# A change to a kernel

A Trainium2 kernel in raw Bass for eight cores. Each change is traced through the code before it is run; then its result is given, and at the end why.

## The inputs

From the reference program:

~~~python
kernel_name = 'mk_macaron_d1_jaxref_r4_82e7c3'
_drawn_inputs = setup_inputs
def setup_inputs(seed: int=0):
    np.random.seed(seed)
    _w = jnp.asarray
    def _L0_attn_setup():
        import jax, jax.numpy as jnp
        import numpy as np
        B, L, E, H = (1, 1024, 256, 16)
        D = E // H
        EPS = 1e-06
        key = jax.random.key(seed)
        k1, k2, k3 = jax.random.split(key, 3)
        x = jax.random.normal(k1, (B, L, E), dtype=jnp.float32)
        qkv_w = jax.random.normal(k2, (E, 3 * E), dtype=jnp.float32) / np.sqrt(E)
        qkv_b = jnp.zeros((3 * E,), dtype=jnp.float32)
        out_w = jax.random.normal(k3, (E, E), dtype=jnp.float32) / np.sqrt(E)
        out_b = jnp.zeros((E,), dtype=jnp.float32)
        return {'x': x, 'qkv_w': qkv_w, 'qkv_b': qkv_b, 'out_w': out_w, 'out_b': out_b}
    _L0_attn_in = _L0_attn_setup()
    def _L0_ffn_setup():
        import jax, jax.numpy as jnp
        import numpy as np
        DIM = 256
        HIDDEN = 768
        SCALE = 1.0 / 127.0
        def _dequant(w_int, dtype):
            return w_int.astype(dtype) * jnp.asarray(SCALE, dtype)
        key = jax.random.key(seed)
        k_x, k_g, k_u, k_d = jax.random.split(key, 4)
        x = jax.random.normal(k_x, (4, 512, DIM), dtype=jnp.float32)
        w_gate = jax.random.randint(k_g, (HIDDEN, DIM), -127, 128, dtype=jnp.int32)
        w_up = jax.random.randint(k_u, (HIDDEN, DIM), -127, 128, dtype=jnp.int32)
        w_down = jax.random.randint(k_d, (DIM, HIDDEN), -127, 128, dtype=jnp.int32)
        return {'x': x, 'w_gate': w_gate, 'w_up': w_up, 'w_down': w_down}
    _L0_ffn_in = _L0_ffn_setup()
    _d = {'L0_attn_x': _L0_attn_in['x'], 'L0_attn_qkv_w': _L0_attn_in['qkv_w'], 'L0_attn_qkv_b': _L0_attn_in['qkv_b'], 'L0_attn_out_w': _L0_attn_in['out_w'], 'L0_attn_out_b': _L0_attn_in['out_b'], 'L0_ffn_w_gate': _L0_ffn_in['w_gate'], 'L0_ffn_w_up': _L0_ffn_in['w_up'], 'L0_ffn_w_down': _L0_ffn_in['w_down']}
    _x0 = _d['L0_attn_x']
    _d['L0_attn_x'] = jax.random.normal(jax.random.fold_in(jax.random.key(seed), 1), (8, 1024, 256), dtype=_x0.dtype)
    del _x0
    return _d
def setup_inputs(seed=0):
    import zlib
    import numpy as np
    out = dict(_drawn_inputs(seed))
    spreads = {'L0_attn_qkv_b': (0.0, 2.0), 'L0_attn_out_b': (0.0, 2.0)}
    factors = {'L0_attn_qkv_w': 24.792, 'L0_attn_out_w': 8.0}
    for name, (base, spread) in spreads.items():
        noise = np.random.default_rng([zlib.crc32(name.encode()), seed]).standard_normal(out[name].shape)
        drawn = base * np.exp(spread * noise) if base else spread * noise
        out[name] = jnp.asarray(drawn.astype(out[name].dtype))
    for name, factor in factors.items():
        out[name] = (out[name] * factor).astype(out[name].dtype)
    return out
~~~

## The kernel

This version passes the check below. Parts that the changes do not touch are left out, as marked.

~~~python
from contextlib import ExitStack
import concourse.bass as bass
from concourse import mybir
FP32 = mybir.dt.float32
FP16 = mybir.dt.float16
I32 = mybir.dt.int32
ALU = mybir.AluOpType
ACT = mybir.ActivationFunctionType
AX = mybir.AxisListType
CORES = 8
P = 128
L, E, H = 1024, 256, 16
D = E // H
F = 768
HALF = L // 2
T = HALF // P
PAIR = 2 * P
SUB = P // 2
GROUP = 32
KE = E // P
# ... lines 21 to 23 left out
W_SCALE = 1.0 / 127.0
XN_UP = 1024.0
H_UP = 0.5
W_UP = 1024.0
O_UP = 4.0
LIMITS = ((128.0, 0.0), (128.0, 0.0), (128.0, 0.0), (16.0, 2.0 ** -6), (16.0, 2.0 ** -6), (4096.0, 0.0))
NL = len(LIMITS)
GATE, UP = 0, 1
# ... lines 32 to 40 stand in the diff
NS = 2 * KF
PARTS = (slice(0, 2 * P), slice(2 * P, F))
N_LN = 6
N_GU = 2 * NS
N_DN = 8
N_CH = 2 * T
N_SUB = 2 * N_CH
N_PROJ = 8
N_VP = 4
def build(nc, x, w_gate, w_up, w_down, w_qkv, b_cols, b_v, w_out, b_out, out):
    x_t = x.rearrange("(h t p) e -> h p t e", h=2, p=P)
    out_t = out.rearrange("(h t p) e -> h p t e", h=2, p=P)
    with ExitStack() as ctx:
        def sb(name, shape, dt=FP32):
            return ctx.enter_context(nc.sbuf_tensor(name, shape, dt))
        def sem(name):
            return ctx.enter_context(nc.semaphore(name))
        ps = ctx.enter_context(nc.psum_tensor("ps", [P, 8, 512], FP32))
# ... lines 59 to 68 left out
        ident = sb("ident", [P, P])
        iota = sb("iota", [P, P])
        row_ones = sb("row_ones", [P, P])
        in_quad = sb("in_quad", [P, GROUP])
        quad = sb("quad", [P, 1])
# ... lines 74 to 83 stand in the diff
        zero = sb("zero", [P, 1])
        den_eps = sb("den_eps", [P, 1])
        zeros16 = sb("zeros16", [P, 512], FP16)
# ... lines 87 to 94 left out
        hits = sb("hits", [P, 2 * NL])
        ones_col = sb("ones_col", [P, 1])
        needed = sb("needed", [1, 2 * NL])
        within = sb("within", [1, 2 * NL])
# ... lines 99 to 102 left out
        xr = sb("xr", [P, 2, T, E])
# ... lines 104 to 117 left out
        elu_m = sb("elu_m", [P, 2, HALF])
        elu_e = sb("elu_e", [P, 2, HALF])
        elu_r = sb("elu_r", [P, 2, HALF])
        kT = sb("kT", [P, KE, HALF])
        qT = sb("qT", [P, KE, HALF])
        qz = sb("qz", [P, KE, 2, HALF])
        kcum = sb("kcum", [P, 2, KE, HALF])
# ... lines 125 to 136 stand in the diff
        gate_up_loaded = [[sem(f"w_{name}_loaded_{i}") for i in range(2)] for name in ("gate", "up")]
        w_down_loaded = sem("w_down_loaded")
        att_w_loaded = [sem("w_qkv_loaded"), sem("w_out_loaded")]
# ... lines 140 to 145 left out
        index_steps = sem("index_steps")
# ... lines 147 to 149 left out
        check_steps = sem("check_steps")
# ... lines 151 to 168 left out
        silu_done = sem("silu_done")
        h_done = sem("h_done")
# ... lines 171 to 173 left out
        res_done = sem("res_done")
# ... lines 175 to 183 left out
        ktok_done = sem("ktok_done")
        qz_done = sem("qz_done")
        kcum_done = sem("kcum_done")
        z_done = sem("z_done")
        den_done = sem("den_done")
        den_copied = sem("den_copied")
        rden_ready = sem("rden_ready")
# ... lines 191 to 197 stand in the diff
        o_lo_done = sem("o_lo_done")
        op_done = sem("op_done")
        res2_done = sem("res2_done")
# ... lines 201 to 208 left out
        def v_pair(keys, t, f, g):
            return v_tok[keys, t, f * 8 + 2 * g:f * 8 + 2 * g + 2, 0:D]
        def v_padded(keys, t, h):
            flat = v_tok[keys, t].rearrange("p h d -> p (h d)")
            at = 2 * D * h - D * (h % 2)
            return flat[:, at:at + 2 * D]
# ... lines 215 to 250 left out
        def _(pool):
# ... lines 252 to 258 left out
            def pow_rstd(at):
                pool.wait_ge(var_ready, at)
                nc.gpsimd.tensor_tensor(rstd[:, :], var_eps[:, :], minus_half[:, :], ALU.pow).then_inc(rstd_ready, 1)
# ... lines 262 to 273 left out
            def lo_of_h(split, b, steps):
                if split:
                    for n in steps:
                        s = n % NS
                        pool.wait_ge(h_hi_done, b * N_GU + (n + 1))
                        nc.gpsimd.tensor_tensor(hT16[:, s // KF, s % KF, 1, :], h32[:, n % 2, :],
                                                hT16[:, s // KF, s % KF, 0, :], ALU.subtract).then_inc(h_lo_done, 1)
            def lo_of_o(split, b, n):
                if split:
                    tok = slice(n % T * P, n % T * P + P)
                    pool.wait_ge(o_hi_done, b * N_CH + (n + 1))
                    nc.gpsimd.tensor_tensor(oT16[:, :, 1, tok], o32[:, :, tok], oT16[:, :, 0, tok],
                                            ALU.subtract).then_inc(o_lo_done, 1)
            def program(split, b):
# ... lines 288 to 290 left out
                pow_rstd(ln + 2)
                lo_of_h(split, b, range(1, 7))
                pow_rstd(ln + 3)
                lo_of_h(split, b, (7, 8, 9, 10))
                attention_in(b, 0)
                add_b_out(b, 0)
                lo_of_h(split, b, (11,))
                lo_of_o(split, b, 0)
                lo_of_o(split, b, 1)
                pow_rstd(ln + 4)
                lo_of_o(split, b, 2)
                lo_of_o(split, b, 3)
                attention_in(b, 1)
                pow_rstd(ln + 5)
                add_b_out(b, 1)
                lo_of_o(split, b, 4)
                lo_of_h(split, b, (12,))
                lo_of_o(split, b, 5)
                lo_of_h(split, b, (13,))
                lo_of_o(split, b, 6)
                lo_of_o(split, b, 7)
                lo_of_h(split, b, (14, 15))
                pow_rstd(ln + 6)
                lo_of_h(split, b, (16,))
                lo_of_h(split, b, range(18, 2 * NS - 1))
# ... lines 316 to 318 left out
        def _(act):
            def float16_of(j, i):
# ... lines 321 to 323 left out
                nc.scalar.activation(w16[:, :, cols], w[:, :, cols].bitcast(I32), ACT.Copy).then_inc(ready, 1)
            def hi_of_attention_weights():
                for w, w16, loaded in ((wqkv, wqkv16, att_w_loaded[0]), (wo, wo16, att_w_loaded[1])):
                    act.wait_ge(loaded, 16)
                    nc.scalar.activation(w16[:, :, 0, :], w[:, :, :], ACT.Copy, scale=W_UP).then_inc(att_hi_done, 1)
            def copy_xt(split, h, at):
                for i in range(2):
                    tok = slice(i * PAIR, i * PAIR + PAIR)
                    dst = xT16[:, h, :, 0, tok] if split else xT[:, h, :, tok]
                    act.wait_ge(xt_done, 2 * (at - 1) + i + 1)
                    nc.scalar.activation(dst, ps[:, XT_BANK[(at - 1) % N_LN] + i, :].rearrange("p (k n) -> p k n", k=KE),
                                         ACT.Copy).then_inc(xt_copied, 1)
            def gate(split, b, steps):
                for n in steps:
                    s = n % NS
                    act.wait_ge(gate_done, b * N_GU + (n + 1))
                    act.wait_ge(h_done, b * N_GU + (n - 1 + 2))
                    nc.scalar.activation(silu[:, n % 2, :], ps[:, GATE, :], ACT.Silu,
                                         scale=W_SCALE / XN_UP).then_inc(silu_done, 1)
                    if split:
                        act.wait_ge(h_done, b * N_GU + (n + 1 + 2))
                        nc.scalar.activation(hT16[:, s // KF, s % KF, 0, :], h32[:, n % 2, :],
                                             ACT.Copy).then_inc(h_hi_done, 1)
            def elu_parts(split, b, h):
                c_att = 1.0 / (XN_UP * (W_UP if split else 1.0))
                for j in range(4):
# ... lines 350 to 352 left out
                    if j % 2 == 0:
                        nc.scalar.activation(elu_m[:, 0, :], src, ACT.Relu, bias=minus_bqk[:, j:j + 1],
                                             scale=-c_att).then_inc(relu_done, 1)
# ... lines 356 to 360 left out
                    nc.scalar.activation(elu_e[:, j % 2, :], elu_m[:, j % 2, :], ACT.Exp,
                                         scale=c_att if j % 2 else -1.0).then_inc(elu_done, 1)
                for f in range(KE):
                    act.wait_ge(kq_done, b * N_PROJ + (4 * h + f + 1 + 2))
                    nc.scalar.activation(qz[:, f, 0, :], qT[:, f, :], ACT.Copy,
                                         scale=parity[:, 0:1]).then_inc(qz_done, 1)
            def copy_k(b, h):
                for i in range(2):
                    act.wait_ge(kt_done, b * N_VP + (2 * h + i + 1))
# ... lines 370 to 380 stand in the diff
                    act.wait_ge(o_done, b * N_CH + (n + 1))
                    nc.scalar.activation(oT16[:, :, 0, tok], o32[:, :, tok], ACT.Copy).then_inc(o_hi_done, 1)
            def load_table(func):
                nc.scalar.activation(spare_act[:, 0:1], zero[:, 0:1], func)
            def program(split, b):
# ... lines 386 to 395 left out
                copy_xt(split, 0, ln + 3)
                gate(split, b, (9, 10))
                load_table(ACT.Exp)
                elu_parts(split, b, 0)
# ... lines 400 to 417 stand in the diff
                hi_of_o(split, b, 7)
                gate(split, b, (14, 15, 16, 17))
                copy_xt(split, 1, ln + 6)
                gate(split, b, range(18, 2 * NS))
            def program_in_float32(split, b):
                for w in (wg, wu, wd):
                    nc.scalar.activation(w[:, :, :], w[:, :, :].bitcast(I32), ACT.Copy).then_inc(ffn_w_ready, 1)
# ... lines 425 to 432 left out
        def _(dve):
# ... lines 434 to 458 left out
            def ln_apply(src, at):
                dve.wait_ge(rstd_ready, at)
                if at > 1:
                    dve.wait_ge(xt_done, 2 * (at - 1))
                for t in range(T):
                    last = nc.vector.tensor_scalar(xn[:, t, :], src[:, t, :], mean[:, t:t + 1],
                                                   rstd[:, t:t + 1], ALU.subtract, ALU.mult)
                    if t % 2:
                        last.then_inc(xn_ready, 1)
# ... lines 468 to 507 left out
            def v_bank(split, b, h, i):
                c_att = 1.0 / (XN_UP * (W_UP if split else 1.0))
                dve.wait_ge(vp_done, b * N_VP + (2 * h + i + 1))
                for t in (2 * i, 2 * i + 1):
                    last = nc.vector.scalar_tensor_tensor(
# ... lines 513 to 516 left out
                last.then_inc(v_done, 1)
            def scan(b, h):
                for f in range(KE):
# ... lines 520 to 522 left out
                    nc.vector.tensor_tensor_scan(kcum[:, h, f, :], ones[:, :], kT[:, f, :],
                                                 kcum[:, 0, f, HALF - 1:HALF] if h else 0.0,
                                                 ALU.mult, ALU.add).then_inc(kcum_done, 1)
# ... lines 526 to 555 stand in the diff
                    dve.wait_ge(op_done, b * N_VP + (2 * h + i + 1))
                    nc.vector.scalar_tensor_tensor(out=xr[:, h, 2 * i:2 * i + 2, :],
                                                   in0=ps[:, OUT_BANK[h] + i, :].rearrange("p (t e) -> p t e", t=2),
                                                   scalar=1.0 / (O_UP * W_UP) if split else 1.0,
                                                   in1=xb[:, h, 2 * i:2 * i + 2, :],
                                                   op0=ALU.mult, op1=ALU.add).then_inc(res2_done, 1)
            def identity():
                nc.vector.memset(row_ones[:, :], 1.0).then_inc(index_steps, 1)
                for q in range(4):
                    rows = slice(GROUP * q, GROUP * q + GROUP)
                    nc.vector.memset(quad[rows, :], float(GROUP * q))
                    nc.vector.memset(quad_sub[rows, :], float(GROUP * (q % 2)))
                dve.wait_ge(index_steps, 1)
                nc.vector.tensor_tensor_scan(iota[:, :], row_ones[:, :], row_ones[:, :], 0.0,
                                             ALU.mult, ALU.add).then_inc(index_steps, 1)
                dve.wait_ge(index_steps, 2)
                nc.vector.transpose(in_quad[:, :], iota[:, 0:GROUP]).then_inc(index_steps, 1)
                dve.wait_ge(index_steps, 3)
                nc.vector.tensor_tensor(index[:, :], in_quad[:, 0:1], quad[:, :], ALU.add).then_inc(index_steps, 1)
                dve.wait_ge(index_steps, 4)
                nc.vector.tensor_scalar(ident[:, :], iota[:, :], index[:, 0:1], None, ALU.is_equal).then_inc(ident_ready, 1)
            def masks():
                nc.vector.tensor_tensor(index_sub[:, :], in_quad[:, 0:1], quad_sub[:, :], ALU.add)
# ... lines 579 to 595 stand in the diff
                    nc.vector.tensor_scalar(minus_bqk[:, :], bqk[:, :], -1.0, None, ALU.mult)
                nc.vector.tensor_scalar(bqk_up[:, :], bqk[:, :], XN_UP * (W_UP if split else 1.0), None,
                                        ALU.mult).then_inc(bqk_up_ready, 1)
# ... lines 599 to 601 left out
            def hits_of_limits():
                own(limits_ready, 1)
                nc.vector.tensor_tensor(hits[:, 0:NL], absmax[:, :], upper[:, :], ALU.is_le)
# ... lines 605 to 611 stand in the diff
                q_or_k(b, h, 0)
                dve.wait_ge(consts_ready, 2)
                dve.wait_ge(bqk_up_ready, b + 1)
# ... lines 615 to 619 left out
                q_or_k(b, h, 3)
                v_bank(split, b, h, 1)
# ... lines 622 to 628 stand in the diff
            nc.vector.memset(ones_col[:, :], 1.0)
            nc.vector.memset(needed[:, 0:NL], float(P))
            nc.vector.memset(needed[:, NL:2 * NL], 1.0)
# ... lines 632 to 637 left out
            def program(split, b):
                ln = b * N_LN
                def step(*ns):
                    for n in ns:
                        gate_times_up(split, b, n)
# ... lines 643 to 674 left out
                step(8)
                lo_of_xt(split, 0, ln + 3)
                step(9, 10)
# ... lines 678 to 705 stand in the diff
                projections_out(split, b, 1)
                own(res2_done, b * 4 + 2)
# ... lines 708 to 735 stand in the diff
                own(res2_done, b * 4 + 4)
                ln_stats(xr[:, 1], ln + 6)
                step(16)
# ... lines 739 to 767 left out
        def _(pe):
# ... lines 769 to 809 left out
            def down(split, b, *steps):
                for n in steps:
                    ffn = n // NS
                    h, k = divmod(n % NS, KF)
                    if split and n == 0:
                        pe.wait_ge(wd16_ready, 1)
                    pe.wait_ge(h_lo_done if split else h_done, b * N_GU + (n + 1 + 2))
                    for i in range(2):
                        if k == 0:
                            pe.wait_ge(res_done, b * N_DN + (4 * ffn + 2 * h + i - 1 + 2))
                        for t in (2 * i, 2 * i + 1):
                            tok = slice(t * P, t * P + P)
                            dst = ps[:, DOWN + i, (t % 2) * E:(t % 2) * E + E]
                            parts = [hT16[:, h, k, r, tok] for r in (HI, LO)] if split else [hT[:, h, k, tok]]
                            for r, part in enumerate(parts):
                                last = nc.tensor.matmul(dst, part, (wd16 if split else wd)[:, k, :],
                                                        start=(k == 0 and r == 0 and t % 2 == 0), stop=(k == KF - 1),
                                                        skip_group_check=True)
                        if k == KF - 1:
                            last.then_inc(dn_done, 1)
# ... lines 830 to 843 left out
            def project_v(split, b, h):
                for i in range(2):
                    for t in (2 * i, 2 * i + 1):
# ... lines 847 to 852 left out
                        last = product(ps[:, V_BANK[h] + i, (t % 2) * E:(t % 2) * E + E], terms)
                    last.then_inc(vp_done, 1)
            def transpose_k(b, h):
                pe.wait_ge(kq_done, b * N_PROJ + (4 * h + 4 + 2))
                for i in range(2):
                    pe.wait_ge(v_done, b * N_VP + (2 * h + i + 1))
                    for t in (2 * i, 2 * i + 1):
                        for f in range(KE):
                            col = (t % 2) * E + f * P
                            last = nc.tensor.transpose(ps[:, V_BANK[h] + i, col:col + P],
                                                       kT[:, f, t * P:t * P + P], ident[:, :])
                    last.then_inc(kt_done, 1)
            def score(b, n, i):
# ... lines 866 to 872 stand in the diff
                    for g in (2 * i, 2 * i + 1):
                        rows = slice(GROUP * g, GROUP * g + GROUP)
# ... lines 875 to 933 stand in the diff
                for i in range(2):
                    for t in (2 * i, 2 * i + 1):
                        tok = slice(t * P, t * P + P)
                        pe.wait_ge(o_lo_done if split else o_done, b * N_CH + (T * h + t + 1))
                        if split:
                            terms = [(oT16[:, f, s, tok], wo16[:, f, r, :]) for f in range(KE) for s, r in pairs]
                        else:
                            terms = [(oT[:, f, tok], wo[:, f, :]) for f in range(KE)]
                        last = product(ps[:, OUT_BANK[h] + i, (t % 2) * E:(t % 2) * E + E], terms)
                    last.then_inc(op_done, 1)
            def program(split, b):
# ... lines 945 to 975 left out
                down(split, b, 7)
                pe.wait_ge(elu_done, b * N_PROJ + 2)
# ... lines 978 to 1016 stand in the diff
                pe.wait_ge(res2_done, b * 4 + 2)
                project_v(split, b, 1)
                keep_clock(NUM, WARM[4])
                transpose_k(b, 1)
# ... lines 1021 to 1060 stand in the diff
                gate_up(split, b, 15)
                gate_up(split, b, 16)
                down(split, b, 14)
# ... lines 1064 to 1070 left out
                for n in range(20, 2 * NS):
                    gate_up(split, b, n)
                    down(split, b, n - 2)
                    if split and n == 2 * NS - 1:
                        count_hits()
# ... lines 1076 to 1082 stand in the diff
                program(split, b)
            pe.wait_ge(zeros_ready, 1)
            program(True, 0)
            again_unless_within(pe, program_in_float32)
_OUT = ((L, E), "float32")
def kernel(**inputs):
# ... lines 1089 to 1092 left out
    bias = a["L0_attn_qkv_b"]
# ... lines 1094 to 1113 left out
~~~

## The check

Each version is built for the chip and then run in the instruction-level simulator with its race detector on. The run must end, and the outputs must be finite and agree with the reference within bounds. A version can fail by a data race, a semaphore race, a deadlock, NaN or inf, wrong values, a read of memory that it has not written, or a refusal by the build. The simulator fills memory that was never written with NaN and refuses most reads of bytes that still belong to an earlier tile.

## Change 1, to the kernel above

~~~diff
--- before.py
+++ after.py
@@ -32,9 +32,10 @@
 DOWN = 2
 SC = 4
 NUM = 6
-STATE = 7
 XT_BANK = (SC, SC, SC, SC, DOWN, SC)
 PROJ_BANK = (GATE, UP, SC, SC + 1)
+SC_BANK = (SC, SC, DOWN, SC, SC, DOWN, SC, SC)
+DEN = GATE
 V_BANK = (NUM, DOWN)
 OUT_BANK = (DOWN, SC)
 WARM = (26, 3, 4, 4, 5, 4)
@@ -74,10 +75,10 @@
         quad_sub = sb("quad_sub", [P, 1])
         index = sb("index", [P, 1])
         index_sub = sb("index_sub", [P, 1])
-        head_start = sb("head_start", [P, 1])
-        from_head = sb("from_head", [P, P])
+        head = sb("head", [P, 1])
         causal_sub = sb("causal_sub", [P, SUB])
-        same_head = sb("same_head", [P, P])
+        head_sel = sb("head_sel", [P, KE, GROUP])
+        resume = sb("resume", [P, KE * GROUP, 2 * T])
         parity = sb("parity", [P, 2])
         ones = sb("ones", [P, HALF])
         minus_half = sb("minus_half", [P, T])
@@ -125,12 +126,17 @@
         z = sb("z", [P, KE, HALF])
         k_tok = sb("k_tok", [P, T, E])
         v_tok = sb("v_tok", [P, T, H, 2 * D])
-        scores = sb("scores", [P, 2, 2, 2, KE, 2, SUB])
-        state = sb("state", [P, KE, 2, D])
-        den = sb("den", [P, KE, HALF])
-        rden = sb("rden", [P, KE, HALF])
+        scores = sb("scores", [P, 3, 2, 2, KE, 2, SUB])
+        kv = sb("kv", [P, KE, 2, D, 2 * T])
+        state = sb("state", [P, 2, KE, GROUP, 2 * T])
+        no_state = sb("no_state", [P, GROUP])
+        den = sb("den", [P, T, GROUP])
+        den_tok = sb("den_tok", [P, T, GROUP])
+        rden_tok = sb("rden_tok", [P, T, H])
+        rden = sb("rden", [P, T, KE, P])
         oT = sb("oT", [P, KE, HALF])
         o32 = sb("o32", [P, KE, HALF])
+        rden_rep = elu_m[:, :, :].rearrange("p j n -> p (j n)").rearrange("p (x d) -> p x d", d=D)
         xT16 = xT[:, :, :, :].bitcast(FP16).rearrange("p h k (s n) -> p h k s n", s=2)
         hT16 = hT[:, :, :, :].bitcast(FP16).rearrange("p h k (s n) -> p h k s n", s=2)
         oT16 = oT[:, :, :].bitcast(FP16).rearrange("p k (s n) -> p k s n", s=2)
@@ -191,7 +197,14 @@
         s_done = sem("s_done")
         masked = sem("masked")
         ku_done = sem("ku_done")
+        kv_done = sem("kv_done")
+        carry_done = sem("carry_done")
         state_done = sem("state_done")
+        past_done = sem("past_done")
+        den_turned = sem("den_turned")
+        rtok_done = sem("rtok_done")
+        rrep_done = sem("rrep_done")
+        spread_done = sem("spread_done")
         pv_done = sem("pv_done")
         o_done = sem("o_done")
         o_hi_done = sem("o_hi_done")
@@ -370,11 +383,32 @@
                     nc.scalar.activation(k_tok[:, 2 * i:2 * i + 2, :],
                                          ps[:, V_BANK[h] + i, :].rearrange("p (t e) -> p t e", t=2),
                                          ACT.Copy).then_inc(ktok_done, 1)
+            def copy_kv(b, h):
+                act.wait_ge(ku_done, b * 2 + (h + 1))
+                if h:
+                    act.wait_ge(state_done, b * 2 + h)
+                for a in range(2):
+                    for v in range(2):
+                        last = nc.scalar.activation(
+                            kv[:, :, v, :, a::2].rearrange("p f e c -> p c f e"),
+                            ps[:, NUM + a, 0:T * KE * GROUP].rearrange("p (c f v e) -> p c f v e", c=T, f=KE, v=2)[:, :, :, v, :],
+                            ACT.Copy, scale=parity[:, v:v + 1])
+                last.then_inc(kv_done, 1)
             def copy_den(b, h):
-                for f in range(KE):
-                    act.wait_ge(den_done, b * 4 + (2 * h + f + 1))
-                    nc.scalar.activation(den[:, f, :], ps[:, GATE + f, :], ACT.Identity,
-                                         bias=den_eps[:, 0:1]).then_inc(den_copied, 1)
+                act.wait_ge(den_done, b * 2 + (h + 1))
+                nc.scalar.activation(den[:, :, :], ps[:, DEN, 0:P].rearrange("p (c i) -> p c i", i=GROUP), ACT.Identity,
+                                     bias=den_eps[:, 0:1]).then_inc(den_copied, 1)
+            def repeat_rden(b, h):
+                act.wait_ge(rtok_done, b * 2 + (h + 1))
+                nc.scalar.activation(rden_rep[:, :, :],
+                                     rden_tok[:, :, :].rearrange("p c h -> p (c h)").unsqueeze(2).broadcast_to([P, T * H, D]),
+                                     ACT.Copy).then_inc(rrep_done, 1)
+            def copy_rden(split, b, h):
+                for i in range(2):
+                    act.wait_ge(spread_done, b * 4 + (2 * h + i + 1))
+                    nc.scalar.activation(rden[:, 2 * i:2 * i + 2],
+                                         ps[:, GATE + i, :].rearrange("p (c f q) -> p c f q", c=2, f=KE),
+                                         ACT.Copy, scale=O_UP if split else 1.0).then_inc(rden_ready, 1)
             def hi_of_o(split, b, n):
                 if split:
                     tok = slice(n % T * P, n % T * P + P)
@@ -400,18 +434,26 @@
                 load_table(ACT.Silu)
                 copy_k(b, 0)
                 gate(split, b, (11,))
+                copy_kv(b, 0)
                 copy_den(b, 0)
+                repeat_rden(b, 0)
+                copy_rden(split, b, 0)
                 load_table(ACT.Exp)
-                for n in range(T):
-                    hi_of_o(split, b, n)
+                hi_of_o(split, b, 0)
+                hi_of_o(split, b, 1)
+                hi_of_o(split, b, 2)
                 copy_xt(split, 1, ln + 4)
+                hi_of_o(split, b, 3)
                 elu_parts(split, b, 1)
                 load_table(ACT.Silu)
                 copy_k(b, 1)
+                copy_kv(b, 1)
                 copy_den(b, 1)
+                repeat_rden(b, 1)
                 copy_xt(split, 0, ln + 5)
+                copy_rden(split, b, 1)
+                gate(split, b, (12,))
                 hi_of_o(split, b, 4)
-                gate(split, b, (12,))
                 hi_of_o(split, b, 5)
                 gate(split, b, (13,))
                 hi_of_o(split, b, 6)
@@ -526,30 +568,34 @@
             def mask(b, n):
                 dve.wait_ge(s_done, b * 2 * N_CH + (2 * n + 2))
                 nc.vector.tensor_tensor(
-                    scores[:, n % 2].rearrange("p w g f v q -> p (w g f v) q"),
-                    ps[:, SC:SC + 2, :].rearrange("p w (x q) -> p (w x) q", q=SUB),
+                    scores[:, n % 3].rearrange("p w g f v q -> p (w g f v) q"),
+                    ps[:, SC_BANK[n]:SC_BANK[n] + 2, :].rearrange("p w (x q) -> p (w x) q", q=SUB),
                     causal_sub[:, :].unsqueeze(1).broadcast_to([P, H, SUB]), ALU.mult).then_inc(masked, 1)
-            def next_state(b, *blocks):
-                for m in blocks:
-                    dve.wait_ge(ku_done, b * (N_SUB - 1) + (m + 1))
-                    nc.vector.tensor_tensor(state[:, :, :, :],
-                                            ps[:, STATE, 0:KE * GROUP].rearrange("p (f v e) -> p f v e", f=KE, v=2),
-                                            parity[:, :].unsqueeze(1).unsqueeze(3).broadcast_to([P, KE, 2, D]),
-                                            ALU.mult).then_inc(state_done, 1)
-            def reciprocals(b, n):
-                tok = slice(n % T * P, n % T * P + P)
-                if n % T == 0:
-                    dve.wait_ge(den_copied, b * 4 + (2 * (n // T) + 2))
-                nc.vector.reciprocal(rden[:, :, tok], den[:, :, tok]).then_inc(rden_ready, 1)
+            def states(b, h):
+                dve.wait_ge(kv_done, b * 2 + (h + 1))
+                if h:
+                    first = kv[:, :, :, :, 0:1].rearrange("p f v e m -> p (f v e) m")
+                    nc.vector.tensor_tensor(first, first, state[:, 0, :, :, 2 * T - 1:2 * T].rearrange("p f x m -> p (f x) m"),
+                                            ALU.add).then_inc(carry_done, 1)
+                    dve.wait_ge(carry_done, b + 1)
+                nc.vector.tensor_tensor_scan(state[:, h].rearrange("p f x m -> p (f x m)"),
+                                             resume[:, :, :].rearrange("p x m -> p (x m)"),
+                                             kv[:, :, :, :, :].rearrange("p f v e m -> p (f v e m)"),
+                                             0.0, ALU.mult, ALU.add).then_inc(state_done, 1)
+            def reciprocals(b, h):
+                dve.wait_ge(den_copied, b * 2 + (h + 1))
+                nc.vector.transpose(den_tok[:, :, :].rearrange("p c i -> p (c i)"),
+                                    den[:, :, :].rearrange("p c i -> p (c i)")).then_inc(den_turned, 1)
+                dve.wait_ge(den_turned, b * 2 + (h + 1))
+                nc.vector.reciprocal(rden_tok[:, :, :], den_tok[:, :, 0:H]).then_inc(rtok_done, 1)
             def normalise(split, b, n):
                 tok = slice(n % T * P, n % T * P + P)
-                dve.wait_ge(rden_ready, b * N_CH + (n + 1))
-                dve.wait_ge(pv_done, b * 2 * N_CH + (2 * n + 2))
-                nc.vector.scalar_tensor_tensor(
-                    out=(o32 if split else oT)[:, :, tok],
-                    in0=ps[:, NUM, 0:KE * P].rearrange("p (f q) -> p f q", f=KE),
-                    scalar=O_UP if split else 1.0, in1=rden[:, :, tok],
-                    op0=ALU.mult, op1=ALU.mult).then_inc(o_done, 1)
+                dve.wait_ge(rden_ready, b * 4 + (n // 2 + 1))
+                dve.wait_ge(pv_done, b * N_CH + (n + 1))
+                nc.vector.tensor_tensor(
+                    (o32 if split else oT)[:, :, tok].rearrange("p f (a q) -> p a f q", a=2),
+                    ps[:, NUM:NUM + 2, n % T * P:n % T * P + P].rearrange("p a (f q) -> p a f q", f=KE),
+                    rden[:, n % T].rearrange("p f (a q) -> p a f q", a=2), ALU.mult).then_inc(o_done, 1)
             def attention_residual(split, b, h):
                 dve.wait_ge(xb_done, b * 2 + (h + 1))
                 for i in range(2):
@@ -579,17 +625,16 @@
                 nc.vector.tensor_scalar(parity[:, 0:1], in_quad[:, 0:1], float(D), None, ALU.is_le)
                 nc.vector.tensor_scalar(parity[:, 1:2], in_quad[:, 0:1], float(D), None, ALU.is_gt).then_inc(index_steps, 1)
                 dve.wait_ge(index_steps, 5)
-                nc.vector.scalar_tensor_tensor(out=head_start[:, :], in0=parity[:, 1:2], scalar=float(D), in1=quad[:, :],
+                nc.vector.tensor_scalar(causal_sub[:, :], iota[:, 0:SUB], index_sub[:, 0:1], None, ALU.is_ge)
+                nc.vector.scalar_tensor_tensor(out=head[:, :], in0=quad[:, :], scalar=1.0 / D, in1=parity[:, 1:2],
                                                op0=ALU.mult, op1=ALU.add).then_inc(index_steps, 1)
-                nc.vector.tensor_scalar(causal_sub[:, :], iota[:, 0:SUB], index_sub[:, 0:1], None, ALU.is_ge)
                 dve.wait_ge(index_steps, 6)
-                nc.vector.tensor_scalar(from_head[:, :], iota[:, :], head_start[:, 0:1], None,
-                                        ALU.subtract).then_inc(index_steps, 1)
+                for f in range(KE):
+                    nc.vector.tensor_scalar(head_sel[:, f, :], iota[:, 0:GROUP], head[:, 0:1], 8.0 * f + 1.0,
+                                            ALU.subtract, ALU.is_equal)
+                nc.vector.memset(resume[:, :, :], 1.0).then_inc(index_steps, 1)
                 dve.wait_ge(index_steps, 7)
-                nc.vector.tensor_scalar(same_head[:, :], from_head[:, :], 0.0, None, ALU.is_gt).then_inc(index_steps, 1)
-                dve.wait_ge(index_steps, 8)
-                nc.vector.scalar_tensor_tensor(out=same_head[:, :], in0=from_head[:, :], scalar=float(D),
-                                               in1=same_head[:, :], op0=ALU.is_le, op1=ALU.mult).then_inc(index_steps, 1)
+                nc.vector.memset(resume[:, :, 0:1], 0.0).then_inc(index_steps, 1)
             def biases(split, b):
                 dve.wait_ge(biases_loaded, 16 * 3)
                 if split:
@@ -605,7 +650,7 @@
                 nc.vector.tensor_tensor(hits[:, NL:2 * NL], absmax[:, :], lower[:, :], ALU.is_ge).then_inc(check_steps, 1)
             def compare_with_limits():
                 dve.wait_ge(hits_counted, 1)
-                nc.vector.tensor_tensor(within[:, :], ps[0:1, STATE, 0:2 * NL], needed[:, :], ALU.is_ge).then_inc(check_steps, 1)
+                nc.vector.tensor_tensor(within[:, :], ps[0:1, NUM, 0:2 * NL], needed[:, :], ALU.is_ge).then_inc(check_steps, 1)
                 dve.wait_ge(check_steps, 2)
                 nc.vector.tensor_reduce(use_split[:, :], within[:, :], AX.X, ALU.min).then_inc(branch_ready, 1)
             def projections_out(split, b, h):
@@ -622,7 +667,7 @@
                 scan(b, h)
             def own(sem_, count):
                 dve.wait_ge(sem_, count)
-            nc.vector.memset(state[:, :, :, :], 0.0).then_inc(state_done, 1)
+            nc.vector.memset(no_state[:, :], 0.0)
             for i, (most, fewest) in enumerate(LIMITS):
                 nc.vector.memset(upper[:, i:i + 1], most)
                 nc.vector.memset(lower[:, i:i + 1], fewest)
@@ -678,28 +723,18 @@
                 projections_out(split, b, 0)
                 step(11)
                 mask(b, 0)
-                next_state(b, 0)
-                next_state(b, 1)
+                states(b, 0)
+                mask(b, 1)
                 reciprocals(b, 0)
-                normalise(split, b, 0)
-                mask(b, 1)
-                reciprocals(b, 1)
-                next_state(b, 2)
-                next_state(b, 3)
-                normalise(split, b, 1)
-                mask(b, 2)
-                reciprocals(b, 2)
-                next_state(b, 4)
                 residual(split, b, 0, 1)
                 own(res_done, b * N_DN + 4 + 2)
                 ln_stats(xr[:, 1], ln + 4)
-                next_state(b, 5)
+                mask(b, 2)
+                ln_apply(xr[:, 1], ln + 4)
+                normalise(split, b, 0)
+                mask(b, 3)
+                normalise(split, b, 1)
                 normalise(split, b, 2)
-                mask(b, 3)
-                ln_apply(xr[:, 1], ln + 4)
-                next_state(b, 6)
-                reciprocals(b, 3)
-                next_state(b, 7)
                 normalise(split, b, 3)
                 lo_of_xt(split, 1, ln + 4)
                 attention_residual(split, b, 0)
@@ -708,28 +743,18 @@
                 ln_stats(xr[:, 0], ln + 5)
                 mask(b, 4)
                 ln_apply(xr[:, 0], ln + 5)
-                next_state(b, 8)
-                reciprocals(b, 4)
+                states(b, 1)
+                mask(b, 5)
                 lo_of_xt(split, 0, ln + 5)
-                next_state(b, 9)
+                reciprocals(b, 1)
+                mask(b, 6)
+                step(12)
                 normalise(split, b, 4)
-                mask(b, 5)
-                next_state(b, 10)
-                reciprocals(b, 5)
-                step(12)
-                next_state(b, 11)
+                mask(b, 7)
+                step(13)
                 normalise(split, b, 5)
-                mask(b, 6)
-                next_state(b, 12)
-                reciprocals(b, 6)
-                step(13)
-                next_state(b, 13)
                 normalise(split, b, 6)
-                mask(b, 7)
-                next_state(b, 14)
-                reciprocals(b, 7)
                 normalise(split, b, 7)
-                nc.vector.memset(state[:, :, :, :], 0.0).then_inc(state_done, 1)
                 step(14)
                 attention_residual(split, b, 1)
                 step(15)
@@ -866,7 +891,9 @@
                 if i == 0 and n % T == 0:
                     pe.wait_ge(qz_done, b * 8 + (4 * (n // T) + 4))
                 if i == 0 and n > 0:
-                    pe.wait_ge(masked, b * N_CH + n)
+                    pe.wait_ge(masked, b * N_CH + (5, 1, 1, 2, 3, 4, 5, 7)[n])
+                if i == 0 and n == 2:
+                    pe.wait_ge(res_done, b * N_DN + 4 + 2)
                 if i == 1:
                     pe.wait_ge(s_done, b * 2 * N_CH + (2 * n + 1))
                 for f in range(KE):
@@ -875,59 +902,79 @@
                         col = i * KE * P + f * P
                         for a in range(2):
                             at = n % T * P + a * SUB
-                            last = nc.tensor.matmul(ps[a * SUB:a * SUB + SUB, SC + g % 2, col:col + P],
+                            last = nc.tensor.matmul(ps[a * SUB:a * SUB + SUB, SC_BANK[n] + g % 2, col:col + P],
                                                     kT[rows, f, at:at + SUB], qz[rows, f, :, at:at + SUB],
                                                     start=True, stop=True)
                 last.then_inc(s_done, 1)
-            def past_and_state(b, n, a):
-                m = 2 * n + a
-                c = n % T
-                at = c * P + a * SUB
-                keys = slice(a * SUB, a * SUB + SUB)
-                if c == 0 and a == 0:
-                    pe.wait_ge(ktok_done, b * N_VP + (2 * (n // T) + 2))
-                pe.wait_ge(state_done, b * N_SUB + (m + 1))
-                if n > 0 and a == 0:
-                    pe.wait_ge(o_done, b * N_CH + n)
-                for f in range(KE):
-                    for g in range(4):
-                        rows = slice(GROUP * g, GROUP * g + GROUP)
-                        nc.tensor.matmul(ps[rows, NUM, f * P + a * SUB:f * P + a * SUB + SUB],
-                                         state[rows, f].rearrange("p v e -> p (v e)"), qT[rows, f, at:at + SUB],
-                                         start=(f == 0 and a == 0), stop=False, skip_group_check=True)
-                if m < N_SUB - 1:
+            def key_values(b, h):
+                pe.wait_ge(ktok_done, b * N_VP + (2 * h + 2))
+                if h:
+                    pe.wait_ge(o_done, b * N_CH + T)
+                for c in range(T):
                     for f in range(KE):
                         for g in range(4):
                             rows = slice(GROUP * g, GROUP * g + GROUP)
                             col = f * P + GROUP * g
-                            last = nc.tensor.matmul(ps[rows, STATE, f * GROUP:(f + 1) * GROUP],
-                                                    k_tok[keys, c, col:col + GROUP], v_pair(keys, c, f, g),
-                                                    start=(m == 0 and f == 0), stop=True, skip_group_check=True)
-                    last.then_inc(ku_done, 1)
-            def values(b, n, a):
+                            at = (c * KE + f) * GROUP
+                            for a in range(2):
+                                keys = slice(a * SUB, a * SUB + SUB)
+                                last = nc.tensor.matmul(ps[rows, NUM + a, at:at + GROUP],
+                                                        k_tok[keys, c, col:col + GROUP], v_pair(keys, c, f, g),
+                                                        start=True, stop=True)
+                last.then_inc(ku_done, 1)
+            def past(b, h):
+                pe.wait_ge(state_done, b * 2 + (h + 1))
+                for c in range(T):
+                    for f in range(KE):
+                        for a in range(2):
+                            at = c * P + a * SUB
+                            m = 2 * c + a
+                            for g in range(4):
+                                rows = slice(GROUP * g, GROUP * g + GROUP)
+                                if m:
+                                    before = state[rows, h, f, :, m - 1]
+                                else:
+                                    before = state[rows, 0, f, :, 2 * T - 1] if h else no_state[rows, :]
+                                last = nc.tensor.matmul(ps[rows, NUM + a, c * P + f * SUB:c * P + f * SUB + SUB],
+                                                        before, qT[rows, f, at:at + SUB],
+                                                        start=(c == 0 and f == 0), stop=False, skip_group_check=True)
+                last.then_inc(past_done, 1)
+            def values(b, n):
                 c = n % T
-                keys = slice(a * SUB, a * SUB + SUB)
-                if a == 0:
-                    pe.wait_ge(masked, b * N_CH + (n + 1))
-                else:
-                    pe.wait_ge(pv_done, b * 2 * N_CH + (2 * n + 1))
+                if c == 0:
+                    pe.wait_ge(past_done, b * 2 + (n // T + 1))
+                pe.wait_ge(masked, b * N_CH + (n + 1))
                 for f in range(KE):
-                    col = f * P + a * SUB
+                    col = c * P + f * SUB
                     for v in range(2):
                         for g in range(4):
-                            last = nc.tensor.matmul(ps[GROUP * g:GROUP * g + GROUP, NUM, col:col + SUB],
-                                                    v_padded(keys, c, 8 * f + 2 * g + v),
-                                                    scores[keys, n % 2, g % 2, g // 2, f, v, :],
-                                                    start=False, stop=True, skip_group_check=True)
+                            for a in range(2):
+                                keys = slice(a * SUB, a * SUB + SUB)
+                                last = nc.tensor.matmul(ps[GROUP * g:GROUP * g + GROUP, NUM + a, col:col + SUB],
+                                                        v_padded(keys, c, 8 * f + 2 * g + v),
+                                                        scores[keys, n % 3, g % 2, g // 2, f, v, :],
+                                                        start=False, stop=True, skip_group_check=True)
                 last.then_inc(pv_done, 1)
-            def denominators(b, h, f, n):
-                pe.wait_ge(z_done, b * 4 + (2 * h + f + 1))
-                if f == 0:
-                    pe.wait_ge(silu_done, b * N_GU + n + 1)
-                else:
-                    pe.wait_ge(h_done, b * N_GU + n + 1 + 2)
-                nc.tensor.matmul(ps[:, GATE + f, :], same_head[:, :], z[:, f, :],
-                                 start=True, stop=True).then_inc(den_done, 1)
+            def denominators(b, h, n):
+                pe.wait_ge(z_done, b * 4 + (2 * h + 2))
+                pe.wait_ge(silu_done, b * N_GU + n + 1)
+                for f in range(KE):
+                    for j in range(4):
+                        rows = slice(GROUP * j, GROUP * j + GROUP)
+                        last = nc.tensor.matmul(ps[rows, DEN, 0:P], head_sel[:, f, :],
+                                                z[:, f, :].rearrange("p (c j i) -> p j c i", j=4, i=GROUP)[:, j],
+                                                start=(f == 0), stop=(f == KE - 1), skip_group_check=True)
+                last.then_inc(den_done, 1)
+            def spread(b, h, n):
+                pe.wait_ge(rrep_done, b * 2 + (h + 1))
+                pe.wait_ge(h_done, b * N_GU + n + 1 + 2)
+                for c in range(T):
+                    for f in range(KE):
+                        last = nc.tensor.transpose(
+                            ps[:, GATE + c // 2, (c % 2) * E + f * P:(c % 2) * E + f * P + P],
+                            rden_rep[:, c * H + 8 * f:c * H + 8 * f + 8, :].rearrange("p h d -> p (h d)"), ident[:, :])
+                    if c % 2:
+                        last.then_inc(spread_done, 1)
             def output(split, b, h):
                 if h == 0:
                     pe.wait_ge(res_done, b * N_DN + 4 + 2)
@@ -978,39 +1025,30 @@
                 gate_up(split, b, 11)
                 transpose_k(b, 0)
                 score(b, 0, 0)
+                down(split, b, 8)
                 score(b, 0, 1)
-                down(split, b, 8)
-                denominators(b, 0, 0, 11)
-                past_and_state(b, 0, 0)
-                values(b, 0, 0)
+                key_values(b, 0)
+                down(split, b, 9)
                 score(b, 1, 0)
-                denominators(b, 0, 1, 11)
-                past_and_state(b, 0, 1)
-                values(b, 0, 1)
+                down(split, b, 10)
                 score(b, 1, 1)
-                down(split, b, 9)
-                past_and_state(b, 1, 0)
-                values(b, 1, 0)
+                denominators(b, 0, 11)
+                down(split, b, 11)
+                past(b, 0)
+                values(b, 0)
                 score(b, 2, 0)
-                down(split, b, 10)
-                past_and_state(b, 1, 1)
-                values(b, 1, 1)
+                values(b, 1)
                 score(b, 2, 1)
-                down(split, b, 11)
-                past_and_state(b, 2, 0)
-                values(b, 2, 0)
                 score(b, 3, 0)
-                pe.wait_ge(den_copied, b * 4 + 2)
+                spread(b, 0, 11)
+                score(b, 3, 1)
+                pe.wait_ge(rden_ready, b * 4 + 2)
                 keep_clock(UP, WARM[2])
-                past_and_state(b, 2, 1)
-                values(b, 2, 1)
-                score(b, 3, 1)
+                values(b, 2)
                 keep_clock(UP, WARM[3])
-                past_and_state(b, 3, 0)
-                values(b, 3, 0)
+                values(b, 3)
+                pe.wait_ge(masked, b * N_CH + T)
                 transpose_xn(ln + 4)
-                past_and_state(b, 3, 1)
-                values(b, 3, 1)
                 output(split, b, 0)
                 wait_xt(split, ln + 4)
                 project_qk(split, b, 1)
@@ -1021,40 +1059,30 @@
                 score(b, 4, 0)
                 keep_clock(UP, WARM[5])
                 score(b, 4, 1)
-                denominators(b, 1, 0, 11)
-                denominators(b, 1, 1, 11)
-                past_and_state(b, 4, 0)
-                values(b, 4, 0)
+                key_values(b, 1)
+                denominators(b, 1, 11)
                 score(b, 5, 0)
-                pe.wait_ge(ktok_done, b * N_VP + 4)
+                past(b, 1)
+                score(b, 5, 1)
+                values(b, 4)
+                score(b, 6, 0)
+                pe.wait_ge(masked, b * N_CH + 6)
                 transpose_xn(ln + 5)
-                past_and_state(b, 4, 1)
-                values(b, 4, 1)
-                score(b, 5, 1)
-                pe.wait_ge(den_copied, b * 4 + 4)
+                score(b, 6, 1)
+                values(b, 5)
+                spread(b, 1, 11)
+                score(b, 7, 0)
+                pe.wait_ge(rden_ready, b * 4 + 4)
                 wait_xt(split, ln + 5)
                 gate_up(split, b, 12, (0,))
-                past_and_state(b, 5, 0)
-                values(b, 5, 0)
-                score(b, 6, 0)
+                score(b, 7, 1)
                 gate_up(split, b, 12, (1,))
-                past_and_state(b, 5, 1)
-                values(b, 5, 1)
-                score(b, 6, 1)
+                values(b, 6)
                 gate_up(split, b, 13, (0,))
-                past_and_state(b, 6, 0)
-                values(b, 6, 0)
-                score(b, 7, 0)
                 gate_up(split, b, 13, (1,))
-                past_and_state(b, 6, 1)
-                values(b, 6, 1)
-                score(b, 7, 1)
+                values(b, 7)
                 down(split, b, 12)
-                past_and_state(b, 7, 0)
-                values(b, 7, 0)
                 gate_up(split, b, 14, (0,))
-                past_and_state(b, 7, 1)
-                values(b, 7, 1)
                 gate_up(split, b, 14, (1,))
                 down(split, b, 13)
                 output(split, b, 1)
@@ -1076,7 +1104,7 @@
                 down(split, b, 2 * NS - 2, 2 * NS - 1)
             def count_hits():
                 pe.wait_ge(check_steps, 1)
-                nc.tensor.matmul(ps[0:1, STATE, 0:2 * NL], ones_col[:, :], hits[:, :],
+                nc.tensor.matmul(ps[0:1, NUM, 0:2 * NL], ones_col[:, :], hits[:, :],
                                  start=True, stop=True).then_inc(hits_counted, 1)
             def program_in_float32(split, b):
                 pe.wait_ge(ffn_w_ready, 3)
~~~

### Trace

1. The diff, in order.
 - Constants: STATE goes; `SC_BANK = (4,4,2,4,4,2,4,4)` and `DEN = GATE` (bank 0) arrive.
 - Buffers: `head`, `head_sel`, `resume`, `kv`, two-half `state`, `no_state`, token-major `den`/`den_tok`/`rden_tok`/`rden`; `scores` has three slots; `rden_rep` aliases `elu_m`.
 - Semaphores: kv_done, carry_done, past_done, den_turned, rtok_done, rrep_done, spread_done.
 - ACT: `copy_kv`, new `copy_den`, `repeat_rden`, `copy_rden`, and a new program order.
 - DVE: `mask` on `SC_BANK`, `states`, `reciprocals` per half, `normalise` over banks 6 and 7, `masks()` constants, a new order.
 - PE: `score` waits, `key_values`, `past`, `values`, `denominators`, `spread`, a new order, and `count_hits` in NUM.

2. Constants. iota counts from 1. `head = quad/16 + parity1` is 0 to 7. `iota - head == 8f+1` selects column 8f+head. Each column block of 32 tokens is accumulated over f with one start per quadrant. `start=(f == 0)` clears bank 0 for one quadrant only; that quadrant's f=1 matmul follows on set bits. The 32x32 transpose turns den[32j+head, c*32+i] into den_tok[32j+i, c*32+head], which is token-major, and `0:H` takes the 16 heads. Columns 16 to 31 hold zero plus eps. This layout closes.

3. Scan. `resume` is 1 except m=0, so each (f,v,e) run restarts. For h=1, m=0 first receives state[0][...,7]. `copy_kv(1)` waits state_done 1 before overwriting kv, so the first scan has read it. `carry_done` guards the in-place add. `past` uses m-1, or the old half's m=7, or `no_state`. At m=7, nothing after it is read except by the next half. Closed.

4. Is a PSUM bank written too soon by `score`? Score 1 reuses 4,5 after masked 1. Score 2 takes 2,3 after res_done 6: the offset 2 plus four residual steps, the last two from `residual(split, b, 0, 1)`. Score 3 needs mask 1, and the table gives 2. Score 4's table entry is only 3, but `pe.wait_ge(masked, b * N_CH + T)` comes before it. Score 5 takes 2,3; `key_values(b, 1)` has waited ktok_done 4, so the K transposes there are copied. Score 6 waits 5 and score 7 waits 7, each covering banks 4,5. `transpose_xn(ln + 5)` uses XT_BANK[4]=DOWN after masked 6. Closed.

5. The scores slots: mask 3 reuses slot 0 after normalise 0 (pv_done 1); mask 4 and mask 5 come after normalise 3; mask 6 needs values 3, also behind normalise 3; mask 7 needs values 4, and normalise 4 precedes it. Closed.

6. NUM banks: `key_values(b, 0)` waits ktok_done 2, so banks 6,7 were evacuated. `past` waits state_done, which follows kv_done, so the ACT reads are over. For h=1 `key_values` waits o_done 4. `past` starts bits once per quadrant and bank at c=0,f=0; later columns find clear bits and overwrite, as the Trainium skill's PSUM page states for groups with disjoint columns. Values then accumulate. Closed.

7. First half, waits between engines. ACT: gate 11, copy_kv(0), copy_den(0), repeat_rden(0), copy_rden(0). PE: score 0, key_values(0), score 1, denominators(0), down 11, past(0). DVE: mask 0, states(0), mask 1, reciprocals(0), residual. copy_kv needs ku_done 1, which PE reaches without DVE beyond mask work. reciprocals needs den_copied 1, after denominators, which need only z and silu. repeat_rden needs rtok_done 1, with nothing in front of it on DVE that needs later ACT work. spread needs rrep_done 1. mask 3 waits score(3,1), behind spread; satisfied. copy_xt(ln+4) comes after hi_of_o(2), whose normalise 2 is ahead of `lo_of_xt(split, 1, ln + 4)`. This half runs through.

8. The alias: `elu_m[:, 0, :]` is rewritten by `elu_parts(split, b, 1)`, and ACT has waited for both spread_done counts in `copy_rden(b, 0)` first, so PE has finished reading rden_rep. Closed for that half.

9. Second half. ACT order is:
 `copy_kv(b, 1)`, `copy_den(b, 1)`, `repeat_rden(b, 1)`, `copy_xt(split, 0, ln + 5)`, `copy_rden(split, b, 1)`.
 DVE order is:
 `states(b, 1)`, `mask(b, 5)`, `lo_of_xt(split, 0, ln + 5)`, `reciprocals(b, 1)`, `mask(b, 6)`.
 With b=0: `repeat_rden` waits `rtok_done >= 2`. The only producer of that second count is the reciprocal inside `reciprocals(b, 1)`, after the DVE reaches it. Before it stands `lo_of_xt(split, 0, ln + 5)`.

10. Can lo_of_xt finish without ACT's copy_xt of the same index? Its body is left out. Its result is the float16 remainder for xT16, and the high part `xT16[:, h, :, 0, tok]` is written only by `copy_xt`, from ps, with `xt_copied` incremented. The printed siblings behave so: `lo_of_h` waits h_hi_done, and `lo_of_o` waits o_hi_done. A remainder must read the high part of ln+5, hence must wait for xt_copied of ln+5. In the run `program(True, 0)` split is true.

11. The cycle then is: DVE in lo_of_xt waits xt_copied for ln+5; ACT reaches copy_xt(ln+5) only after repeat_rden(b,1); that waits rtok_done 2; DVE issues this only after lo_of_xt. Does any other order break it? ACT and DVE issue from in-order queues and a wait blocks all that follows. Before the change, ACT had only copy_den(1) ahead of copy_xt, and copy_den waited on PE alone, so no cycle existed. In the first half the pair is safe because reciprocals(0) is far ahead of lo_of_xt(ln+4).

12. Are its inputs reached? PE meets key_values(1), denominators(1), score 5, past(1), values 4, score(6,0), then masked 6 and transpose_xn(ln+5): mask 5 precedes lo_of_xt, so PE gets on. It then goes through score(6,1) and values 5 and stops at spread(1), waiting rrep_done 2. All three engines stand still, on every schedule.

13. The remainder: step 12 before normalise 4 agrees with gate 12 before hi_of_o(4) on ACT; count_hits in NUM comes at the end, after attention. Neither adds an earlier fault. No printed new access was found unordered. The one unseen point is lo_of_xt's wait, forced by the high part it must subtract. Forecast: the run stops in the second half's attention, a deadlock between ACT and DVE.

Verdict before the run: it deadlocks (chance of passing: 5 in 100).

### Result

The version deadlocked.

~~~text
DeadlockException: Deadlock detected!
simulate(): machine quiescent with 58 timeline(s) still parked — deadlock:
  core 0 I-152: parked on SemWait { wait: SyncWait { sync_type: semaphore, id: 175, ant_name: Some("o_hi_done"), wait_mode: sem_ge_imm, wait_value: Some(1), wait_reg: None }, receive_overhead_ns: 35 }
  core 0 I-2220: parked on SemWait { wait: SyncWait { sync_type: semaphore, id: 163, ant_name: Some("masked"), wait_mode: sem_ge_imm, wait_value: Some(4), wait_reg: None }, receive_overhead_ns: 29 }
[cut]
~~~

## Trying a fix

The cut message shows I-152 waiting for `o_hi_done` 1, the wait of Pool's `lo_of_o(split, b, 0)`, and I-2220 waiting for `masked` 4, which fits PE's `values(b, 3)`. Both lie in the first half. The change put `ln_apply(xr[:, 1], ln + 4)` before `normalise(split, b, 0)` and `mask(b, 3)` on DVE. It waits for `rstd_ready` 4, but Pool runs `pow_rstd(ln + 4)` only after `lo_of_o` 0 and 1, which need normalise 0. Pool must take the power first; `ln_stats` already precedes both, so DVE's order can stay. Two later cycles need mending: the one of steps 9 to 11, and DVE's `step(13)`, which likely waits for `silu_done` 14 from `gate` 13, behind `hi_of_o(5)`, which needs normalise 5 after `step(13)`.

~~~diff
--- before.py
+++ after.py
@@ -309,7 +309,7 @@
                 add_b_out(b, 0)
                 lo_of_h(split, b, (11,))
+                pow_rstd(ln + 4)
                 lo_of_o(split, b, 0)
                 lo_of_o(split, b, 1)
-                pow_rstd(ln + 4)
                 lo_of_o(split, b, 2)
                 lo_of_o(split, b, 3)
@@ -746,12 +746,12 @@
                 states(b, 1)
                 mask(b, 5)
+                reciprocals(b, 1)
                 lo_of_xt(split, 0, ln + 5)
-                reciprocals(b, 1)
                 mask(b, 6)
                 step(12)
                 normalise(split, b, 4)
                 mask(b, 7)
+                normalise(split, b, 5)
                 step(13)
-                normalise(split, b, 5)
                 normalise(split, b, 6)
                 normalise(split, b, 7)
~~~

Pool's power now needs only `ln_stats`. `reciprocals(b, 1)` needs `den_copied` 2, which PE and ACT supply without `lo_of_xt`. Normalise 5 needs `rden_ready` 3 and `pv_done` 6, both due before `gate` 13. No count and no buffer changes. The remaining risk is a fault that the first deadlock hid: an unseen wait in a left-out body, or `normalise` reading banks 6 and 7 while later `values` write other columns there. The orders close on paper, so passing is likelier than not. Chance of passing: 77 in 100.

The patched version failed with a data race.

~~~text
PsumBankConflict: PSUM bank conflict (core 0): PE WRITE(ps) and the earlier DVE READ(ps) both use PSUM bank 6, partitions 0-31, and nothing orders them: the earlier instruction is DVE instruction #154 and engine PE is only synchronized with DVE instructions through #147. Two engines may not access one 2048-byte PSUM bank within the same 32-partition quadrant at the same time, reads included and whether or not their bytes overlap (here partitions 0-127 on DVE and 0-31 on PE): the bank is one single-ported RAM per partition and the hardware does not arbitrate. On trn2 the NEFF runs to completion and NRT reports TRAINIUM_NC_ERROR_TYPE_PSUM_COLLISION (NRT_EXEC_COMPLETED_WITH_ERR, code 1004), a colliding read can return corrupted data and a colliding Activation or DVE write is mostly dropped; measured for every pairing of a PE write, an Activation read or write and a DVE read or write in one block, clean across quadrants and across banks. Order the two with a semaphore wait, or put them on different banks. (neuron-cc's scheduler fences such pairs, in a pass concourse does not run; Tile se
~~~

### A second try, on top of the first

The deadlock no longer stops the run; the change hid a bank conflict behind it. A PE write and the earlier DVE read #154 meet in bank 6, partitions 0-31, while PE knows DVE only through #147. `normalise` reads NUM and NUM + 1 over 128 partitions, and `values` writes other columns of those banks. The old `past_and_state` waited for `o_done` n; the new `values` waits only for `masked` and, at c 0, `past_done`. Thus `values(b, 2)` is not held behind normalise 0 and 1, nor `values(b, 3)` behind normalise 2; the second half repeats this. By the Trainium skill's PSUM page, such accesses collide even in disjoint columns. A wait for `o_done` n is missing where c is 2 or 3. At c 1 it would deadlock: `rden_ready` comes from `spread`, which PE issues after that `values`.

~~~diff
--- before.py
+++ after.py
@@ -944,4 +944,6 @@
                 if c == 0:
                     pe.wait_ge(past_done, b * 2 + (n // T + 1))
+                if c > 1:
+                    pe.wait_ge(o_done, b * N_CH + n)
                 pe.wait_ge(masked, b * N_CH + (n + 1))
                 for f in range(KE):
~~~

`values` 2 and 6 now follow two finished normalises, `values` 3 and 7 a third. The opposite direction holds, since `rden_ready` descends from `spread`, behind `values` 1 and 5. No cycle arises: mask 3 and mask 7 need scores issued earlier, and `step(13)`, ahead of normalise 6, needs only `gate_up` 13, issued before `values` 7. The remaining risk is another bank pair in a left-out body or wrong values, neither reached yet. Chance of passing: 80 in 100.

The patched version passed the check.

The pass confirms that the three orders and the wait in `values` suffice together; the patched version was not run on a chip. The patch cures both faults and gives up overlap of `values` 2, 3, 6, 7 with earlier `normalise` calls. No run tested a hunk of the first try alone; the wait in `values` is all that differs between the last two runs. The two DVE swaps rest on guesses at `lo_of_xt` and `gate_times_up`. "`step(13)` ... needs only `gate_up` 13" is false: its activation comes from ACT's `gate` 13, behind `hi_of_o` 5.

## Why change 1 failed

In the kernel before the change the same Pool order was safe because `normalise` 0 and 1 preceded `ln_apply(xr[:, 1], ln + 4)` on DVE. The rule comes from the code: each engine stops at its own wait, and a circle of waits never ends. These are semaphore waits with no timing in them, so a chip would hang too (not run).

The second rule is the bank rule of the Trainium skill's PSUM page: two engines need an order wherever they touch one bank within one 32-partition quadrant, reads included. Before the change two waits gave it. `normalise` waited for the last product of its block, and PE waited for `o_done` n before it wrote NUM for block n.

The trace in hindsight. The outcome was right but by a wrong cause: steps 9 to 12 blame the second half, which the run never reached.

Step 7, "This half runs through.", is false: Pool's order was never walked.

Step 12, "stops at spread(1)", is false: a wait for `masked` 4 was printed, while PE's waits before that `spread` include one for 6.

Step 6's "Closed." is false: it checks `key_values` and `past` against the readers of banks 6 and 7, but not `values` against `normalise`. Step 13, "No printed new access was found unordered", fails likewise; it also misses a likely cycle of `hi_of_o` 5, `normalise` 5, `step(13)` and `gate` 13.

Step 10 guesses at a left-out body. Its cycle is likely, but no run showed it, and the patched version has neither of these two cycles.

Step 1 calls `den` and `rden` token-major, which is false: `den` holds heads on the partitions until the transpose of step 2 makes `den_tok`, and `spread` turns the reciprocals back before they reach `rden`.

To carry over. When instructions on one in-order engine are reordered, walk every engine that feeds or drains them, unchanged ones too, and follow each blocked wait to its producer's place in the queue. When a removed block held a wait, check which accesses it kept apart, those to one PSUM bank included.
